# A change to a kernel

A Trainium2 kernel in raw Bass. Each change is traced through the code before it is run; then its result is given, and at the end why.

## The inputs

From the reference program:

~~~python
kernel_name = 'mk_gps_d2_gnn_r16_a771d1'
~~~

The reference program's inputs, by name, type and shape:

~~~text
x: float32 [625, 1024]
src: int32 [20000]
dst: int32 [20000]
edge_type_8: int32 [20000]
L0_gnn_weight: float32 [8, 1024, 1024]
L0_gnn_root: float32 [1024, 1024]
L0_gnn_bias: float32 [1024]
L0_gnn_w_gate: float32 [2048, 1024]
L0_gnn_b_gate: float32 [1024]
L0_mix_Wq: float32 [1024, 1024]
L0_mix_bq: float32 [1024]
L0_mix_Wk: float32 [1024, 1024]
L0_mix_bk: float32 [1024]
L0_mix_Wv: float32 [1024, 1024]
L0_mix_bv: float32 [1024]
L0_mix_Wo: float32 [1024, 1024]
L0_mix_bo: float32 [1024]
L0_ffn_q_nw: float32 [255, 1024]
L0_ffn_q_nb: float32 [255]
L0_ffn_q_w1: float32 [256, 1024, 16]
L0_ffn_q_b1: float32 [256, 16]
L0_ffn_q_w2: float32 [256, 16, 1024]
L0_ffn_q_b2: float32 [256, 1024]
L0_ffn_k_nw: float32 [255, 1024]
L0_ffn_k_nb: float32 [255]
L0_ffn_k_w1: float32 [256, 1024, 16]
L0_ffn_k_b1: float32 [256, 16]
L0_ffn_k_w2: float32 [256, 16, 1024]
L0_ffn_k_b2: float32 [256, 1024]
L0_ffn_v_nw: float32 [255, 1024]
L0_ffn_v_nb: float32 [255]
L0_ffn_v_w1: float32 [256, 1024, 16]
L0_ffn_v_b1: float32 [256, 16]
L0_ffn_v_w2: float32 [256, 16, 1024]
L0_ffn_v_b2: float32 [256, 1024]
L0_ffn_f_nw: float32 [255, 1024]
L0_ffn_f_nb: float32 [255]
L0_ffn_f_w1: float32 [256, 1024, 16]
L0_ffn_f_b1: float32 [256, 16]
L0_ffn_f_w2: float32 [256, 16, 1024]
L0_ffn_f_b2: float32 [256, 1024]
L1_gnn_W: float32 [1024, 1024]
L1_gnn_b: float32 [1024]
L1_mix_Wq: float32 [1024, 1024]
L1_mix_bq: float32 [1024]
L1_mix_Wk: float32 [1024, 1024]
L1_mix_bk: float32 [1024]
L1_mix_Wv: float32 [1024, 1024]
L1_mix_bv: float32 [1024]
L1_mix_Wo: float32 [1024, 1024]
L1_mix_bo: float32 [1024]
L1_ffn_index_b: int32 [128]
L1_ffn_index_t: int32 [128]
L1_ffn_sw1: float32 [512, 1024]
L1_ffn_sb1: float32 [512]
L1_ffn_sw2: float32 [512, 1024]
L1_ffn_sb2: float32 [512]
L1_ffn_sw3: float32 [1024, 512]
L1_ffn_sb3: float32 [1024]
L1_ffn_s_ln_g: float32 [512]
L1_ffn_s_ln_b: float32 [512]
L1_ffn_sg_w: float32 [1, 1024]
L1_ffn_sg_b: float32 [1]
L1_ffn_eg_w: float32 [8, 1024]
L1_ffn_eg_b: float32 [8]
L1_ffn_exp_bias: float32 [8]
L1_ffn_ew1: float32 [8, 512, 1024]
L1_ffn_eb1: float32 [8, 512]
L1_ffn_ew2: float32 [8, 512, 1024]
L1_ffn_eb2: float32 [8, 512]
L1_ffn_ew3: float32 [8, 1024, 512]
L1_ffn_eb3: float32 [8, 1024]
L1_ffn_sel_ln_g: float32 [512]
L1_ffn_sel_ln_b: float32 [512]
~~~

## The kernel

This version passes the check below. Parts that the changes do not touch are left out, as marked.

~~~python
from contextlib import ExitStack
import numpy as np
import concourse.bass as bass
from concourse import mybir
F32 = mybir.dt.float32
BF16 = mybir.dt.bfloat16
F32R = mybir.dt.float32r
I32 = mybir.dt.int32
U32 = mybir.dt.uint32
U16 = mybir.dt.uint16
F16 = mybir.dt.float16
ALU = mybir.AluOpType
ACT = mybir.ActivationFunctionType
AX_X = mybir.AxisListType.X
N = 625
T = 125
NT = N // T
HC = 313
NC2 = 2 * HC
D = 1024
P = 128
KC = D // P
R = 8
# ... lines 24 to 28 left out
LEAVES = 256
LEAF_W = 16
DEPTH = 8
GROUP_LEAVES = P // LEAF_W
GROUPS = LEAVES // GROUP_LEAVES
STEPS = GROUPS + NT - 1
# ... lines 35 to 37 left out
HID = 512
HK = HID // P
RING = 8
# ... lines 41 to 45 left out
COLS = {}
_at = 0
# ... lines 48 to 54 stand in the diff
    _at += _n
NCOLS = _at
# ... lines 57 to 64 stand in the diff
BESIDE = [("q0", m) for m in range(4, 8)] + [("o0", m) for m in range(8)] + [("root", m) for m in range(8)]
def packs_beside(name, m):
    if (name, m) not in BESIDE:
        return range(0)
    at = BESIDE.index((name, m))
    return range(at * PACKS // len(BESIDE), (at + 1) * PACKS // len(BESIDE))
AT, SLOT, JOB = {}, [], {}
def _job(name, i, slot):
    AT[name, i] = len(SLOT)
    JOB.setdefault(name, len(SLOT))
    SLOT.append(slot)
_next = 0
# ... lines 77 to 87 stand in the diff
                     ("coef", 1), ("scat", 8)]):
    for _i in range(_n):
# ... lines 90 to 97 left out
        if (_name, _i) == ("gate_x", 1):
            _job("sums", 0, _next)
# ... lines 100 to 108 stand in the diff
class Count:
    def __init__(self, n=0):
# ... lines 111 to 113 left out
    def next(self, by=1):
        self.n += by
        return self.now()
    def now(self):
        return self.turn + self.n if not isinstance(self.turn, int) else self.n + self.turn
    def before(self, n):
# ... lines 120 to 128 left out
def gps_kernel(nc, x_tok, xT, wts, tree_w, tree_b2, tree_tab, edges, cols, mix_rows, head_rows, tree, ident_in, gate_cols, gate_rows, eb12, eb3,
# ... lines 130 to 132 left out
    with ctx:
# ... lines 134 to 139 left out
        def sem(name):
# ... lines 141 to 147 stand in the diff
        asum = sb("asum", [P, NT, NC2])
        tmp_a = sb("tmp_a", [P, 1024])
        tmp_b = sb("tmp_b", [P, 1024])
        mu = sb("mu", [P, NC2])
        rstd = sb("rstd", [P, NC2])
        ident = sb("ident", [P, P])
        ones = sb("ones", [P, P])
        col = sb("col", [P, NCOLS])
        tree_sb = sb("tree_sb", [P, 2, LEAVES], BF16)
# ... lines 157 to 159 left out
        iota_n = sb("iota_n", [P, NC2])
# ... lines 161 to 163 left out
        def tok(b):
            return big[0:T, b, :].rearrange("p (t d) -> p t d", t=NT)
        X, XN, B2, B3, B4, B5, B6 = (feat(i) for i in range(7))
# ... lines 167 to 207 left out
        def halves(ap):
            return ap.rearrange("p (h c) -> p h c", h=2)
        def pair(j, rows=P):
# ... lines 211 to 213 left out
        product_ready = sem("product_ready")
        psum_free = [sem(f"psum_free{i}") for i in range(PAIRS)]
        operands_ready = sem("operands_ready")
# ... lines 217 to 247 left out
        out_ready = sem("out_ready")
# ... lines 249 to 260 stand in the diff
        xn_back = sem("xn_back")
# ... lines 262 to 284 stand in the diff
        onehot = small[:, 18:26]
# ... lines 286 to 295 left out
        leaf_c = small[0:T, 88:93]
        key_c = small[0:T, 93:98]
        rank_c = small[0:T, 98:103]
        cnt = small[:, 103:105]
        upto = small[:, 105:107]
# ... lines 301 to 306 left out
        mix_rows_sb = [big[0:1, 4, 0:2048], big[0:1, 5, 0:2048]]
        bd = big[:, 6, 3040:3040 + KC * P].rearrange("p (h c) -> p h c", h=KC)
# ... lines 309 to 316 stand in the diff
        moe_x = big[:, 3, 3072:4096].rearrange("p (k m) -> p k m", k=KC)
        hot_tok = big[0:T, 3, 4096:4096 + NT * P].rearrange("p (t m) -> p t m", t=NT)
# ... lines 319 to 333 left out
        def await_taken(eng, n):
            for s in range(PAIRS):
                if uses(n, s):
                    eng.wait_ge(psum_free[s], uses(n, s))
        def await_one(eng, n):
            eng.wait_ge(psum_free[SLOT[n]], uses(n, SLOT[n]) + 1)
# ... lines 340 to 395 left out
        def _(pool):
# ... lines 397 to 418 left out
            pool.dma_start(X, xT).then_inc(x_in, 16)
            await_taken(pool, JOB["ln0_back4"] + 1)
            pool.dma_start(xn_dram, XN).then_inc(xn_spilled, 16)
            pool.wait_ge(xn_rows_spilled, 16)
            await_taken(pool, JOB["kv0"] + KC)
            pool.dma_start(tok(3), xn_rows_dram).then_inc(xn_rows_back, 16)
            await_taken(pool, AT["o0", KC - 1] + 1)
            pool.dma_start(res_dram, X).then_inc(res_spilled, 16)
# ... lines 427 to 431 left out
            def bias_rows(layer):
# ... lines 433 to 489 stand in the diff
            for dst, src in moe_loads:
                pool.dma_start(dst, src).then_inc(rows_in, 16)
        @block.tensor
        def _(pe):
# ... lines 494 to 496 left out
            def mm(o, lhsT, rhs, start, stop, inc=None):
                ins = pe.matmul(o, lhsT, rhs, start=start, stop=stop)
                if inc is not None:
                    ins.then_inc(inc, 1)
                elif held[0]:
                    ins.then_inc(pieces_used, held[0])
                    held[0] = 0
                return ins
            def begin(n=None):
                n = job.n if n is None else n
                if uses(n, SLOT[n]):
                    pe.wait_ge(psum_free[SLOT[n]], job.before(n))
                return ps[SLOT[n]]
            def taken_all():
                await_taken(pe, job.n)
# ... lines 512 to 516 left out
            def feature_major(lhs_rhs, between=()):
                acc = begin(job.n + len(between))
                last = len(lhs_rhs) - 1
                for k, (lhsT, rhs) in enumerate(lhs_rhs):
                    for h in range(2):
                        mm(acc[0:lhsT.free_size(), 512 * h:512 * h + HC], lhsT,
                           rhs[:, HC * h:HC * (h + 1)], k == 0, k == last,
                           product_ready if (k, h) == (last, 1) else None)
                    if k < len(between):
                        count_pack(between[k])
                job.next()
# ... lines 528 to 538 left out
            def weight_block(act, n_out=8, name=None):
                for m in range(n_out):
                    w = next_piece()
                    feature_major([(w[:, P * k:P * (k + 1)], act[:, k, :]) for k in range(KC)],
                                  packs_beside(name, m))
                    held[0] += 1
# ... lines 545 to 585 left out
            def turn_back(b, t):
                acc = begin()
                for k in range(KC):
                    at = 512 * (k // 4) + T * (k % 4)
                    ins = pe.transpose(acc[:, at:at + T], tok(b)[:, t, P * k:P * (k + 1)], ident[0:T, 0:T])
                ins.then_inc(product_ready, 1)
                job.next()
# ... lines 593 to 645 left out
            for r in range(R):
# ... lines 647 to 651 left out
                for m in range(KC):
# ... lines 653 to 657 left out
                    for k in range(KC):
                        for w, part in ((high, 0), (high, 1), (low, 0)):
                            for h in range(2):
                                at = NC2 * k + HC * h
# ... lines 662 to 667 left out
            pe.wait_ge(operands_ready, stage("u"))
# ... lines 669 to 689 stand in the diff
                mm(acc[:, 1:2], tri, cnt[:, 1:2], False, True)
                for lt in range(2):
# ... lines 692 to 708 stand in the diff
                    acc = begin()
# ... lines 710 to 716 left out
                def output(parity, behind):
                    n = job.n - behind
                    pe.wait_ge(psum_free[SLOT[n]], job.before(n) + 1)
# ... lines 720 to 726 left out
                pe.wait_ge(operands_ready, stage(f"plan_{f}"))
# ... lines 728 to 737 left out
                for step in range(LOOPED, STEPS):
                    if step + 1 < STEPS:
# ... lines 740 to 756 stand in the diff
            for t in range(NT):
                await_one(pe, JOB["scores"] + t)
                acc = begin()
                for k in range(NT):
                    at = T * k if k < 4 else 512
                    ins = pe.transpose(acc[0:T, at:at + T], probs[:, t, T * k:T * (k + 1)],
                                       ident[0:T, 0:T])
# ... lines 764 to 780 stand in the diff
            for t in range(NT):
                acc = begin()
                for s in range(NT):
                    at = T * s if s < 4 else 512
                    ins = pe.transpose(acc[0:T, at:at + T], asum[0:T, s, T * t:T * (t + 1)],
                                       ident[0:T, 0:T])
                ins.then_inc(product_ready, 1)
# ... lines 788 to 795 left out
            pe.wait_ge(operands_ready, stage("x_mixed1"))
# ... lines 797 to 881 left out
        def _(act):
# ... lines 883 to 939 left out
            def tree_steps(f):
                func = ACT.Gelu if f == "f" else ACT.Relu
                fi = "qkvf".index(f)
                job = Count(JOB[f"steps_{f}"])
                def hidden(step, parity):
                    g = act.value_load(plan[0:1, fi, 0, bass.ds(step, 1)], min_val=0, max_val=GROUPS - 1)
                    act.wait_ge(product_ready, job.now() + 1)
                    act.activation(hid[:, parity, :], ps[SLOT[job.n]][:, 0:T], func,
                                   bias=col[:, bass.ds(g + COLS[f"{f}_b1"], 1)]).then_inc(from_scalar, 1)
                act.wait_ge(operands_ready, stage(f"plan_{f}"))
                hidden(0, 0)
                job.n += 1
                with act.Fori(0, LOOPED // UNROLL) as i:
                    job.enter(i, 2 * UNROLL)
                    for u in range(UNROLL):
                        hidden(i * UNROLL + (u + 1), (u + 1) % 2)
                        job.n += 2
                job.leave(LOOPED // UNROLL - 1, 2 * UNROLL)
                for step in range(LOOPED + 1, STEPS):
                    hidden(step, step % 2)
                    job.n += 2
# ... lines 961 to 970 stand in the diff
                for t in range(NT + 2):
                    if t < NT:
                        root_of_var(t)
# ... lines 974 to 980 stand in the diff
                act.activation(halves(dst[:, m, :]), halves(out_ready_at(j)[:])[:, :, 0:HC], ACT.Identity,
                               bias=col[:, COLS[bias] + m:COLS[bias] + m + 1]).then_inc(psum_free[SLOT[j]], 1)
            for m in range(KC):
                take_block("gate_x", m, B3, "gate_b")
            await_taken(act, JOB["gate_x"] + KC + 1)
            act.dma_start(gate_dram, B3).then_inc(gate_spilled, 16)
# ... lines 987 to 1009 left out
            for r in range(R):
# ... lines 1011 to 1018 left out
                else:
                    act.wait_ge(counts_done, 1)
                    act.dma_start(B4, res_dram).then_inc(res_back, 16)
                    act.dma_start(B6, xn_dram).then_inc(xn_back, 16)
# ... lines 1023 to 1025 left out
            for k in range(KC):
                act.wait_ge(to_scalar, told.next())
# ... lines 1028 to 1038 stand in the diff
            act.activation(dis, dis, ACT.Sqrt).then_inc(from_scalar, 1)
            mix_tokens(1)
# ... lines 1041 to 1044 left out
            for c in range(HK):
                j = JOB["shared"] + 2 * c
                act.wait_ge(product_ready, j + 1)
                if c >= 2:
                    out_taken(j - 3)
                act.activation(halves((tmp_a, tmp_b)[c % 2][:, 0:NC2]), pair(j), ACT.Silu,
                               bias=col[:, COLS["sb1"] + c:COLS["sb1"] + c + 1]).then_inc(psum_free[SLOT[j]], 1)
# ... lines 1052 to 1070 left out
        def _(v):
            job = Count()
            heard = Count()
            def product(rows=P):
                v.wait_ge(product_ready, job.now() + 1)
                p = pair(job.n, rows)
                job.next()
                return p
            def wide(rows=P):
                v.wait_ge(product_ready, job.now() + 1)
                p = ps[SLOT[job.n]][0:rows, :]
                job.next()
                return p
            def freed():
                return psum_free[SLOT[job.n - 1]]
            def scalar_done():
                v.wait_ge(from_scalar, heard.next())
            def bias(name, k=0):
                return col[:, COLS[name] + k:COLS[name] + k + 1]
# ... lines 1090 to 1190 left out
            def mix_query(layer, m):
                p = product()
                scalar_done()
                at = KC * (2 * layer + 1) + m
                v.scalar_tensor_tensor(halves(B2[:, m, :]), p, shifted[:, at:at + 1],
                                       halves(buffer(m)[:, 0:NC2]), ALU.add, ALU.max).then_inc(freed(), 1)
            def mix_apply(layer):
# ... lines 1198 to 1200 left out
                v.reciprocal(mu[0:HEADS, :], mu[0:HEADS, :]).then_inc(operands_ready, 1)
                for hp in range(KC):
                    v.wait_ge(psum_free[SLOT[job.n]], uses(job.n, SLOT[job.n]) + 1)
# ... lines 1204 to 1234 stand in the diff
                turn = turns[:, 0:GROUPS]
# ... lines 1236 to 1242 stand in the diff
                for k in range(NT - 1):
                    v.scalar_tensor_tensor(spare[k % 2], ends, float(T * (k + 1)), so_far, ALU.is_ge,
# ... lines 1245 to 1254 left out
                v.tensor_tensor(tile, iota_n[0:1, 0:STEPS], group, ALU.subtract)
# ... lines 1256 to 1270 stand in the diff
                def hidden(g, tile, parity):
                    scalar_done()
                    v.scalar_tensor_tensor(hid[:, 2 + parity, :], leaf_sorted[f][:, bass.ds(tile * T, T)],
                                           col[:, bass.ds(g + COLS["row_leaf"], 1)], hid[:, parity, :],
# ... lines 1275 to 1284 stand in the diff
                    heard.enter(i, UNROLL)
                    tile = load(1, i * UNROLL)
                    for u in range(UNROLL):
                        step = i * UNROLL + (u + 1)
                        after = load(1, step)
                        hidden(load(0, step), after, (u + 1) % 2)
                        output(tile)
                        v.drain()
                        tile = after
                job.leave(LOOPED // UNROLL - 1, 2 * UNROLL)
                heard.leave(LOOPED // UNROLL - 1, UNROLL)
                for step in range(LOOPED, STEPS):
                    if step + 1 < STEPS:
# ... lines 1298 to 1312 stand in the diff
            v.tensor_copy(edge_f, edge_i)
# ... lines 1314 to 1479 left out
            for m in range(KC):
# ... lines 1481 to 1485 left out
                v.tensor_tensor(X[:, m, :], B5[:, m, :], B4[:, m, :], ALU.add)
# ... lines 1487 to 1513 stand in the diff
                v.tensor_copy(probs[:, t, HC:N], s[:, 1, 0:N - HC])
# ... lines 1515 to 1520 left out
                v.reciprocal(row_sum[:, t:t + 1], row_sum[:, t:t + 1])
# ... lines 1522 to 1527 stand in the diff
                              p[:, 0:4 * T].rearrange("p (k c) -> p k c", k=4))
                v.tensor_copy(probsT[:, 4, T * t:T * (t + 1)], p[:, 512:512 + T]).then_inc(freed(), 1)
            for m in range(KC):
                add_product(XN, m)
            v.drain()
# ... lines 1533 to 1550 stand in the diff
            norm("ln2", 2)
            v.tensor_reduce(dis, asum[0:T, :, 0:N], AX_X, ALU.add)
# ... lines 1553 to 1563 left out
            ins.then_inc(operands_ready, 1)
# ... lines 1565 to 1727 left out
            v.engine_nop().then_inc(out_ready, 1)
# ... lines 1729 to 1736 left out
def columns(vec):
    return vec.reshape(-1, P).T
def tree_pieces(w1, w2):
    first = by_output(w1.transpose(1, 0, 2).reshape(D, LEAVES * LEAF_W))
    return interleave(first, by_row(w2.reshape(LEAVES * LEAF_W, D)))
def tree_tables():
# ... lines 1743 to 1750 stand in the diff
    return out
def tree_matrix():
    m = np.zeros((LEAVES, LEAVES), np.float32)
    for leaf in range(LEAVES):
        node = 0
        for level in range(DEPTH):
            right = leaf >> (DEPTH - 1 - level) & 1
            m[node, leaf] = 1.0 if right else -1.0
            node = 2 * node + 1 + right
    return m
def kernel(**a):
# ... lines 1762 to 1792 left out
    tables = {k: columns(v) for k, v in parts.items()}
    for f in "qkvf":
        tables[f"{f}_nb"] = columns(padded(a[f"L0_ffn_{f}_nb"]))
# ... lines 1796 to 1801 stand in the diff
    n_edges = a["src"].shape[0]
# ... lines 1803 to 1827 left out
    first = 8 + 8 * R + 16 + 32 + 6
# ... lines 1829 to 1833 left out
~~~

## The check

Each version is built for the chip and then run in the instruction-level simulator with its race detector on. The run must end, and the outputs must be finite and agree with the reference within bounds. A version can fail by a data race, a semaphore race, a deadlock, NaN or inf, wrong values, a read of memory that it has not written, or a refusal by the build. The simulator fills memory that was never written with NaN and refuses most reads of bytes that still belong to an earlier tile.

## Change 1, to the kernel above

~~~diff
--- before.py
+++ after.py
@@ -48,7 +48,7 @@
 for _name, _n in [("gnn0_b", 8), ("gate_b", 8), ("mix0_bq", 8), ("mix0_bo", 8),
                   ("q_nb", 2), ("k_nb", 2), ("v_nb", 2), ("f_nb", 2),
                   ("q_b1", GROUPS), ("k_b1", GROUPS), ("v_b1", GROUPS), ("f_b1", GROUPS),
-                  ("row_leaf", GROUPS),
+                  ("row_leaf", GROUPS), ("rights", 2),
                   ("gnn1_b", 8), ("mix1_bq", 8), ("mix1_bo", 8),
                   ("sb1", 4), ("sb2", 4), ("sb3", 8), ("ln_g", 4), ("ln_b", 4)]:
     COLS[_name] = _at
@@ -57,8 +57,12 @@
 def norm_jobs(name):
     order = ["in0", "in1", "in2", "back0", "in3", "back1", "in4", "back2", "back3", "back4"]
     return [(f"{name}_{k}", 1) for k in order]
-def route_jobs(f):
-    return [(f"nodes_{f}", 2), (f"leaves_{f}", 2), (f"order_{f}", 4)]
+def nodes_job(f):
+    return [(f"nodes_{f}", 2)]
+def leaf_jobs(f):
+    return [(f"leaves_{f}", 2), (f"key_{f}", 1), (f"leafc_{f}", 1), (f"upto_{f}", 1)]
+def order_jobs(f):
+    return [(f"order_{f}", 1), (f"sorted_{f}", 1)]
 def mix_jobs(layer):
     return [(f"k{layer}", 5), (f"v{layer}", 5), (f"kv{layer}", 8), (f"q{layer}", 8), (f"norm{layer}", 1),
             (f"apply{layer}", 16), (f"o{layer}", 8)]
@@ -77,11 +81,13 @@
 for _name, _n in ([(f"ln0_back{_t}", 1) for _t in range(NT)] + [("gate_x", 8)] + mix_jobs(0) + [("root", 8)]
                   + [(f"{k}{r}", n) for r in range(R) for k, n in (("cnt", 1), ("agg", 8), ("rel", 8))]
                   + [("gate", 8)]
-                  + norm_jobs("ln1") + route_jobs("q") + route_jobs("k") + route_jobs("v")
-                  + [("sort_q", 8), ("steps_q", 2 * STEPS), ("sort_k", 8), ("steps_k", 2 * STEPS),
-                     ("turn_q", 8), ("sort_v", 8), ("steps_v", 2 * STEPS), ("turn_k", 8)]
-                  + [("scores", 5), ("probsT", 5), ("att", 8), ("tokB", 5)] + route_jobs("f")
-                  + [("sort_f", 8), ("steps_f", 2 * STEPS), ("turn_f", 8)]
+                  + norm_jobs("ln1") + nodes_job("q") + nodes_job("k") + leaf_jobs("q") + nodes_job("v") + order_jobs("q")
+                  + leaf_jobs("k") + leaf_jobs("v") + order_jobs("k") + order_jobs("v")
+                  + [("sort_q", NT), ("steps_q", 2 * STEPS), ("sort_k", NT), ("steps_k", 2 * STEPS),
+                     ("turn_q", NT), ("sort_v", NT), ("steps_v", 2 * STEPS), ("turn_k", NT)]
+                  + [("scores", 5), ("probsT", 5), ("att", 8), ("tokB", 5)]
+                  + nodes_job("f") + leaf_jobs("f") + order_jobs("f")
+                  + [("sort_f", NT), ("steps_f", 2 * STEPS), ("turn_f", NT)]
                   + norm_jobs("ln2") + [("adjT", 5), ("rowsum", 1), ("agg_l1", 8), ("gcn", 8)] + mix_jobs(1)
                   + norm_jobs("ln3") + [("shared", 8), ("lns", 2), ("so", 8), ("gather", 1),
                      ("moe_sel", 1), ("onehotT", 1), ("eb3", 1), ("exp", 4 * EXPERTS), ("hit", 1),
@@ -100,9 +106,9 @@
             _next = (_next + 1) % PAIRS
 def uses(n, slot):
     return SLOT[:n].count(slot)
-ROUTE_STAGES = ("cnt", "pos", "cmp", "plan")
-STAGES = (["norm0", "u", "x_mixed"] + [f"{k}_{f}" for f in "qkv" for k in ROUTE_STAGES]
-          + ["post_q", "post_k", "y"] + [f"{k}_f" for k in ROUTE_STAGES] + ["post_f", "x_ffn0", "adj", "norm1m", "x_mixed1", "sh", "gather", "onehot"]
+STAGES = (["norm0", "u", "x_mixed", "perm_q", "passed_q", "plan_q", "found_q"]
+          + [f"{k}_{f}" for f in "kv" for k in ("perm", "passed", "plan")] + ["found_k", "found_v"]
+          + ["y", "y_rows"] + [f"{k}_f" for k in ("perm", "passed", "plan", "found")] + ["x_ffn0", "adj", "norm1m", "x_mixed1", "sh", "gather", "onehot"]
           + [f"z{e}" for e in range(EXPERTS)] + ["scatter"])
 def stage(name):
     return STAGES.index(name) + 1
@@ -141,7 +147,7 @@
             return ctx.enter_context(nc.semaphore(name))
         x_dram, res_dram, xn_dram = (nc.dram_tensor(n, (P, KC, NC2), F32).ap()
                                      for n in ("x_spill", "residual_spill", "xn_spill"))
-        in_dram = {f: nc.dram_tensor(f"sorted_in_{f}", (N, D), F32).ap() for f in "qkvf"}
+        rows_dram = {k: nc.dram_tensor(f"rows_{k}", (N, D), F32).ap() for k in ("xn", "y")}
         out_dram = {f: nc.dram_tensor(f"sorted_out_{f}", (N, D), F32).ap() for f in "qkvf"}
         big = sb("big", [P, 7, 5120])
         ring = [sb(f"ring{i}", [P, 1024]) for i in range(RING)]
@@ -249,12 +255,11 @@
         out_done = sem("out_done")
         tables_in = sem("tables_in")
         x_spilled = sem("x_spilled")
-        scattered = sem("scattered")
-        sorted_in = sem("sorted_in")
-        out_stored = sem("out_stored")
-        rows_back = [sem(f"rows_back{t}") for t in range(NT)]
-        b2_in = [sem(f"b2_in{u}") for u in range(2)]
-        b2_used = sem("b2_used")
+        rows_stored = {k: sem(f"rows_stored_{k}") for k in ("xn", "y")}
+        sorted_in = {f: sem(f"sorted_in_{f}") for f in "qkvf"}
+        b2_in = {f: sem(f"b2_in_{f}") for f in "qkvf"}
+        out_stored = {f: sem(f"out_stored_{f}") for f in "qkvf"}
+        rows_back = {f: sem(f"rows_back_{f}") for f in "qkvf"}
         x_back = sem("x_back")
         gate_back = sem("gate_back")
         res_back = sem("res_back")
@@ -262,23 +267,28 @@
         shared = sb("hid_plan_heads", [P, 1024])
         hid = shared[:, 0:4 * T].rearrange("p (a t) -> p a t", a=4)
         plan = shared[0:1, 512:512 + 8 * STEPS].bitcast(I32).rearrange("p (f a s) -> p f a s", f=4, a=2)
+        order_i = shared[:, 808:828].bitcast(I32).rearrange("p (f t) -> p f t", f=4)
         head_of = shared[0:HEADS, :]
         rank_i = sb("rank_i", [P, 4, NT], I32)
         leaf_i = sb("leaf_i", [P, 4, NT], I32)
-        route = big[:, 5, :]
-        mask = route[:, 0:2 * NC2].rearrange("p (a n) -> p a n", a=2)
-        signs = route[:, 1280:1280 + NC2].bitcast(BF16).rearrange("p (a n) -> p a n", a=2)
-        key_row = route[:, 2048:2048 + NC2]
-        passed = route[:, 2800:2800 + NC2].bitcast(BF16).rearrange("p (a n) -> p a n", a=2)
-        meet = route[0:1, 3500:3500 + STEPS * (GROUPS - 1)].rearrange("p (i g) -> p i g", i=STEPS)
+        route = {f: big[:, 4 if f == "k" else 5, :] for f in "qkvf"}
+        mask = {f: route[f][:, 0:NC2].bitcast(BF16).rearrange("p (a n) -> p a n", a=2) for f in "qkvf"}
+        signs = {f: route[f][:, 640:640 + NC2].bitcast(BF16).rearrange("p (a n) -> p a n", a=2) for f in "qkvf"}
+        passed = {f: route[f][:, 1280:1280 + NC2].bitcast(BF16).rearrange("p (a n) -> p a n", a=2) for f in "qkvf"}
+        key_row = {f: route[f][:, 1920:1920 + NC2] for f in "qkvf"}
+        perm = {f: route[f][0:T, 2560:2560 + NT * HC].bitcast(BF16).rearrange("p (t n) -> p t n", t=NT)
+                for f in "qkvf"}
+        id_cols = {f: route[f][0:T, 4200:4208].bitcast(BF16)[:, 0:3 * NT].rearrange("p (t c) -> p t c", t=NT)
+                   for f in "qkvf"}
+        meet = big[0:1, 6, 0:STEPS * (GROUPS - 1)].rearrange("p (i g) -> p i g", i=STEPS)
         tab = big[:, 6, 1280:1280 + 512]
         tri = tab[:, 0:P]
-        leaf_wide = tab[:, P:3 * P].rearrange("p (a c) -> p a c", a=2)
+        leaf_wide = tab[:, P:2 * P].bitcast(BF16).rearrange("p (a c) -> p a c", a=2)
         below = tab[:, 3 * P:3 * P + 2 * GROUPS].rearrange("p (a g) -> p a g", a=2)
         ones_bf = tab[:, 448:512].bitcast(BF16)
-        leaf_sorted = {"q": big[:, 6, 0:NC2], "k": big[:, 6, 640:640 + NC2], "v": mu[:], "f": mu[:]}
-        out_tok = {"q": tok(5), "k": tok(0), "v": tok(5), "f": tok(5)}
-        out_flat = {"q": big[0:T, 5, :], "k": big[0:T, 0, :], "v": big[0:T, 5, :], "f": big[0:T, 5, :]}
+        leaf_sorted = {"q": mu[:], "k": rstd[:], "v": tmp_a[:, 0:NC2], "f": mu[:]}
+        out_slot = {"q": 0, "k": 2, "v": 5, "f": 2}
+        back_slot = {"q": 0, "k": 2, "v": 0, "f": 3}
         token_id = small[:, 0:NT]
         dis = small[0:T, 5:5 + NT]
         leaf_less = small[:, 10:18]
@@ -309,8 +319,8 @@
         key_sum = big[:, 6, 4064:4064 + KC * HEADS].rearrange("p (h c) -> p h c", h=KC)
         head_sums = big[:, 6, 3040:4192]
         k_tok, v_tok = (tok(2), tok(3)), (tok(3), tok(4))
-        probs = big[0:T, 5, 0:NT * NC2].rearrange("p (t n) -> p t n", t=NT)
-        probsT = big[0:T, 4, 0:NT * NC2].rearrange("p (t n) -> p t n", t=NT)
+        probs = big[0:T, 4, 0:NT * NC2].rearrange("p (t n) -> p t n", t=NT)
+        probsT = big[0:T, 2, 0:NT * NC2].rearrange("p (t n) -> p t n", t=NT)
         adjT = big[0:T, 3, 0:NT * NC2].rearrange("p (t n) -> p t n", t=NT)
         sh = big[:, 3, 0:HK * NC2].rearrange("p (k n) -> p k n", k=HK)
         sh_sq = big[:, 5, 0:HK * NC2].rearrange("p (k n) -> p k n", k=HK)
@@ -433,57 +443,67 @@
                 pool.wait_ge(rows_free, layer + 1)
                 pool.dma_start(mix_rows_sb[layer], mix_rows[layer:layer + 1, :]).then_inc(rows_in, 16)
                 pool.dma_start(head_of, head_rows).then_inc(rows_in, 16)
-            def scatter(f):
+            def rows_out(k, b):
+                pool.dma_start(rows_dram[k].rearrange("(t p) d -> p t d", p=T), tok(b)
+                               ).then_inc(rows_stored[k], 16)
+            def gather_sorted(f):
                 fi = "qkvf".index(f)
-                pool.wait_ge(operands_ready, stage(f"pos_{f}"))
                 for t in range(NT):
                     pool.indirect_dma_start(
-                        in_dram[f], bass.IndirectOffsetOnAxis(ap=rank_i[0:T, fi, t:t + 1].bitcast(U32), axis=0),
-                        tok(2)[:, t, 0:D], None).then_inc(scattered, 16)
-                pool.wait_ge(scattered, 16 * NT * (fi + 1))
-            def load_sorted(f):
-                pool.dma_start(tok(3)[:, :, 0:D], in_dram[f].rearrange("(t p) d -> p t d", p=T)
-                               ).then_inc(sorted_in, 16)
+                        tok(3)[:, t, :], None, rows_dram["y" if f == "f" else "xn"],
+                        bass.IndirectOffsetOnAxis(ap=order_i[0:T, fi, t:t + 1].bitcast(U32), axis=0)
+                    ).then_inc(sorted_in[f], 16)
+            def gather_b2(f):
+                fi = "qkvf".index(f)
+                for t in range(NT):
+                    pool.indirect_dma_start(
+                        tok(out_slot[f])[:, t, :], None, tree_b2[fi],
+                        bass.IndirectOffsetOnAxis(ap=leaf_i[0:T, fi, t:t + 1].bitcast(U32), axis=0)
+                    ).then_inc(b2_in[f], 16)
             def rows_to_tokens(f):
                 fi = "qkvf".index(f)
-                await_taken(pool, JOB[f"steps_{f}"] + 2 * STEPS)
-                pool.dma_start(out_dram[f].rearrange("(t p) d -> p t d", p=T), out_tok[f]
-                               ).then_inc(out_stored, 16)
-                pool.wait_ge(out_stored, 16 * (fi + 1))
-                if f in "kv":
-                    before = "turn_q" if f == "k" else "turn_k"
-                    await_taken(pool, JOB[before] + 8)
+                for t in range(NT):
+                    await_one(pool, JOB[f"steps_{f}"] + min(2 * (GROUPS + t), 2 * STEPS - 1))
+                    pool.dma_start(out_dram[f][T * t:T * (t + 1), :], tok(out_slot[f])[:, t, :]
+                                   ).then_inc(out_stored[f], 16)
+                pool.wait_ge(out_stored[f], 16 * NT)
                 for t in range(NT):
                     pool.indirect_dma_start(
-                        tok(2)[:, t, 0:D], None, out_dram[f],
+                        tok(back_slot[f])[:, t, :], None, out_dram[f],
                         bass.IndirectOffsetOnAxis(ap=rank_i[0:T, fi, t:t + 1].bitcast(U32), axis=0)
-                    ).then_inc(rows_back[t], 16)
-                    at = fi * NT + t
-                    if at >= 2:
-                        pool.wait_ge(b2_used, at - 1)
-                    pool.indirect_dma_start(
-                        (tmp_a, tmp_b)[at % 2][0:T, :], None, tree_b2[fi],
-                        bass.IndirectOffsetOnAxis(ap=leaf_i[0:T, fi, t:t + 1].bitcast(U32), axis=0)
-                    ).then_inc(b2_in[at % 2], 16)
+                    ).then_inc(rows_back[f], 16)
             pool.wait_ge(operands_ready, stage("x_mixed"))
             pool.dma_start(x_dram, X).then_inc(x_spilled, 16)
             pool.dma_start(tab, tree_tab).then_inc(tables_in, 16)
-            scatter("q")
-            load_sorted("q")
-            scatter("k")
-            scatter("v")
-            await_taken(pool, JOB["sort_q"] + 8)
-            load_sorted("k")
+            await_taken(pool, JOB["ln1_back4"] + 1)
+            rows_out("xn", 2)
+            pool.wait_ge(operands_ready, stage("found_q"))
+            pool.wait_ge(rows_stored["xn"], 16)
+            gather_sorted("q")
+            pool.wait_ge(x_spilled, 16)
+            gather_b2("q")
+            pool.wait_ge(operands_ready, stage("found_k"))
+            gather_b2("k")
+            await_taken(pool, JOB["sorted_v"] + 1)
+            gather_b2("v")
+            await_taken(pool, JOB["sort_q"] + NT)
+            gather_sorted("k")
             rows_to_tokens("q")
-            await_taken(pool, JOB["sort_k"] + 8)
-            load_sorted("v")
+            await_taken(pool, JOB["sort_k"] + NT)
+            gather_sorted("v")
             rows_to_tokens("k")
+            await_taken(pool, JOB["turn_q"] + NT)
+            rows_to_tokens("v")
+            await_taken(pool, JOB["att"] + 8)
             pool.dma_start(X, x_dram).then_inc(x_back, 16)
-            rows_to_tokens("v")
-            pool.wait_ge(operands_ready, stage("y"))
             pool.dma_start(tab, tree_tab).then_inc(tables_in, 16)
-            scatter("f")
-            load_sorted("f")
+            pool.wait_ge(operands_ready, stage("y_rows"))
+            rows_out("y", 2)
+            pool.wait_ge(rows_stored["y"], 16)
+            pool.wait_ge(operands_ready, stage("found_f"))
+            gather_sorted("f")
+            gather_b2("f")
+            await_taken(pool, JOB["sort_f"] + NT)
             rows_to_tokens("f")
             bias_rows(1)
             pool.wait_ge(rows_free, 3)
@@ -669,21 +689,21 @@
             weight_block(B2)
             pe.wait_ge(operands_ready, stage("x_mixed"))
             norm("ln1", 2)
-            def route_ffn(f):
-                weight_block(XN, 2)
-                taken_all()
+            def route_leaves(f):
+                for nt in range(2):
+                    await_one(pe, JOB[f"nodes_{f}"] + nt)
                 for lt in range(2):
-                    feature_major([(tree_sb[:, nt, P * lt:P * (lt + 1)], signs[:, nt, :])
+                    feature_major([(tree_sb[:, nt, P * lt:P * (lt + 1)], signs[f][:, nt, :])
                                    for nt in range(2)])
-                taken_all()
-                feature_major([(leaf_wide[:, lt, :], mask[:, lt, :]) for lt in range(2)])
+                for lt in range(2):
+                    await_one(pe, JOB[f"leaves_{f}"] + lt)
+                feature_major([(leaf_wide[:, lt, :], mask[f][:, lt, :]) for lt in range(2)])
                 acc = begin()
                 for t in range(NT):
                     for lt in range(2):
-                        mm(acc[0:T, t:t + 1], mask[:, lt, T * t:T * (t + 1)], leaf_wide[:, lt, 0:1],
+                        mm(acc[0:T, t:t + 1], mask[f][:, lt, T * t:T * (t + 1)], leaf_wide[:, lt, 0:1],
                            lt == 0, lt == 1, product_ready if (t, lt) == (NT - 1, 1) else None)
                 job.next()
-                pe.wait_ge(operands_ready, stage(f"cnt_{f}"))
                 acc = begin()
                 mm(acc[:, 0:1], tri, cnt[:, 0:1], True, True)
                 mm(acc[:, 1:2], ones[:], cnt[:, 0:1], True, False)
@@ -692,17 +712,19 @@
                     mm(acc[0:1, 512:512 + GROUPS], cnt[:, lt:lt + 1], below[:, lt, :], lt == 0, lt == 1,
                        product_ready if lt else None)
                 job.next()
-                pe.wait_ge(operands_ready, stage(f"cmp_{f}"))
-                feature_major([(ones_bf, passed[:, lt, :]) for lt in range(2)])
+            def route_order(f):
+                pe.wait_ge(operands_ready, stage(f"perm_{f}"))
+                acc = begin()
+                for s in range(NT):
+                    for t in range(NT):
+                        mm(acc[0:T, 3 * s:3 * s + 3], perm[f][:, t, T * s:T * (s + 1)], id_cols[f][:, t, :],
+                           t == 0, t == NT - 1, product_ready if (s, t) == (NT - 1, NT - 1) else None)
+                job.next()
+                pe.wait_ge(operands_ready, stage(f"passed_{f}"))
+                feature_major([(ones_bf, passed[f][:, lt, :]) for lt in range(2)])
             def turn_rows(b):
-                for m in range(KC):
-                    acc = begin()
-                    for t in range(NT):
-                        at = T * t if t < 4 else 512
-                        ins = pe.transpose(acc[:, at:at + T], tok(b)[:, t, P * m:P * (m + 1)],
-                                           ident[0:T, 0:T])
-                    ins.then_inc(product_ready, 1)
-                    job.next()
+                for t in range(NT):
+                    turn_back(b, t)
             def tree_steps(f):
                 fi = "qkvf".index(f)
                 def hidden(step):
@@ -740,17 +762,24 @@
                         hidden(step + 1)
                     output(step % 2, 2)
             pe.wait_ge(tables_in, 16)
+            weight_block(XN, 2)
+            weight_block(XN, 2)
+            route_leaves("q")
+            weight_block(XN, 2)
+            route_order("q")
+            route_leaves("k")
+            route_leaves("v")
+            route_order("k")
+            route_order("v")
             for f in "qkv":
-                route_ffn(f)
-            for f in "qkv":
-                pe.wait_ge(sorted_in, 16 * ("qkv".index(f) + 1))
+                if f == "v":
+                    pe.wait_ge(rows_back["q"], 16 * NT)
+                    turn_rows(back_slot["q"])
+                pe.wait_ge(sorted_in[f], 16 * NT)
                 turn_rows(3)
                 tree_steps(f)
-                if f == "k":
-                    pe.wait_ge(operands_ready, stage("post_q"))
-                    turn_rows(2)
-            pe.wait_ge(operands_ready, stage("post_k"))
-            turn_rows(2)
+            pe.wait_ge(rows_back["k"], 16 * NT)
+            turn_rows(back_slot["k"])
             taken_all()
             for t in range(NT):
                 feature_major([(B6[:, k, T * t:T * (t + 1)], B3[:, k, :]) for k in range(KC)])
@@ -764,17 +793,20 @@
                 ins.then_inc(product_ready, 1)
                 job.next()
             taken_all()
+            pe.wait_ge(rows_back["v"], 16 * NT)
             for m in range(KC):
-                feature_major([(tok(2)[:, t, P * m:P * (m + 1)], probsT[:, t, :]) for t in range(NT)])
+                feature_major([(tok(0)[:, t, P * m:P * (m + 1)], probsT[:, t, :]) for t in range(NT)])
             pe.wait_ge(operands_ready, stage("y"))
             to_token_major(XN)
             pe.wait_ge(tables_in, 32)
-            route_ffn("f")
-            pe.wait_ge(sorted_in, 64)
+            weight_block(XN, 2)
+            route_leaves("f")
+            route_order("f")
+            pe.wait_ge(sorted_in["f"], 16 * NT)
             turn_rows(3)
             tree_steps("f")
-            pe.wait_ge(operands_ready, stage("post_f"))
-            turn_rows(2)
+            pe.wait_ge(rows_back["f"], 16 * NT)
+            turn_rows(back_slot["f"])
             pe.wait_ge(operands_ready, stage("x_ffn0"))
             norm("ln2", 2)
             pe.wait_ge(operands_ready, stage("adj"))
@@ -961,10 +993,9 @@
             def root_of_var(t, of=ln_scale):
                 act.wait_ge(to_scalar, told.next())
                 act.activation(of[t % 2], of[t % 2], ACT.Sqrt).then_inc(from_scalar, 1)
-            def take_back(name, t):
-                j = JOB[f"{name}_back{t}"]
+            def take_turned(j, dst, t):
                 p = out_ready_at(j)
-                act.activation(XN[:, :, T * t:T * (t + 1)].rearrange("p (h k) n -> p h k n", h=2),
+                act.activation(dst[:, :, T * t:T * (t + 1)].rearrange("p (h k) n -> p h k n", h=2),
                                halves(p[:])[:, :, 0:4 * T].rearrange("p h (k n) -> p h k n", k=4),
                                ACT.Copy).then_inc(psum_free[SLOT[j]], 1)
             def norm(name, twice=False):
@@ -974,7 +1005,7 @@
                         if twice:
                             root_of_var(t)
                     if t >= 2:
-                        take_back(name, t - 2)
+                        take_turned(JOB[f"{name}_back{t - 2}"], XN, t - 2)
             norm("ln0")
             def take_block(name, m, dst, bias):
                 j = AT[name, m]
@@ -1028,11 +1059,20 @@
                 act.activation(B3[:, k, :], B2[:, k, :], ACT.Tanh).then_inc(from_scalar, 1)
             norm("ln1", twice=True)
             for f in "qkv":
+                if f == "v":
+                    for t in range(NT):
+                        take_turned(JOB["turn_q"] + t, B6, t)
+                for t in range(NT):
+                    take_turned(JOB[f"sort_{f}"] + t, B4, t)
                 tree_steps(f)
+            for t in range(NT):
+                take_turned(JOB["turn_k"] + t, B3, t)
             for t in range(NT):
                 act.wait_ge(to_scalar, told.next())
                 act.activation(probs[:, t, 0:N], probs[:, t, 0:N], ACT.Exp, bias=row_max[:, t:t + 1],
                                scale=D ** -0.5, accum_out=row_sum[:, t:t + 1]).then_inc(from_scalar, 1)
+            for t in range(NT):
+                take_turned(JOB["sort_f"] + t, B4, t)
             tree_steps("f")
             norm("ln2")
             act.wait_ge(to_scalar, told.next())
@@ -1204,31 +1244,37 @@
                     job.next()
                     v.tensor_tensor(halves(B2[:, hp, :]), product(), halves(buffer(hp)[:, 0:NC2]),
                                     ALU.mult).then_inc(freed(), 1)
-            def route_ffn(f):
+            def route_signs(f):
+                assert job.n == JOB[f"nodes_{f}"]
+                v.tensor_scalar(halves(signs[f][:, 0, :]), product(), bias(f"{f}_nb", 0), 0.0, ALU.add,
+                                ALU.is_gt)
+                first = freed()
+                v.tensor_scalar(halves(signs[f][:, 1, :]), product(), bias(f"{f}_nb", 1), 0.0, ALU.add,
+                                ALU.is_gt)
+                v.drain()
+                v.memset(signs[f][:, :, N:NC2], 0.5).then_inc(freed(), 1)
+                v.engine_nop().then_inc(first, 1)
+            def route_leaves(f):
                 fi = "qkvf".index(f)
-                for nt in range(2):
-                    v.tensor_scalar(halves(tmp_a[:, 0:NC2]), product(), bias(f"{f}_nb", nt), 0.0,
-                                    ALU.add, ALU.is_gt)
-                    v.drain()
-                    v.tensor_scalar(signs[:, nt, :], tmp_a[:, 0:NC2], 2.0, -1.0, ALU.mult,
-                                    ALU.add).then_inc(freed(), 1)
-                    v.drain()
                 for lt in range(2):
-                    v.tensor_scalar(halves(mask[:, lt, :]), product(), float(DEPTH), None,
-                                    ALU.is_equal).then_inc(freed(), 1)
-                v.drain()
-                v.tensor_reduce(cnt, mask[:, :, 0:N], AX_X, ALU.add).then_inc(operands_ready, 1)
-                v.scalar_tensor_tensor(halves(key_row), product(), 1024.0, halves(iota_n[:]), ALU.mult,
+                    v.tensor_scalar(halves(mask[f][:, lt, :]), product(), bias("rights", lt), 0.0,
+                                    ALU.is_equal, ALU.add,
+                                    accum_out=cnt[:, lt:lt + 1]).then_inc(freed(), 1)
+                v.scalar_tensor_tensor(halves(key_row[f]), product(), 1024.0, halves(iota_n[:]), ALU.mult,
                                        ALU.add).then_inc(freed(), 1)
+                v.tensor_copy(id_cols[f][:, :, 0], token_id[0:T, 0:1].broadcast_to([T, NT]))
+                v.tensor_copy(id_cols[f][:, :, 1], iota_n[0:T, 0:NT])
                 v.tensor_copy(leaf_c, wide(T)[:, 0:NT]).then_inc(freed(), 1)
                 v.drain()
+                v.tensor_copy(id_cols[f][:, :, 2], leaf_c)
                 v.scalar_tensor_tensor(key_c, leaf_c, 1024.0, token_id[0:T, :], ALU.mult, ALU.add)
-                v.tensor_copy(leaf_i[0:T, fi, :], leaf_c)
                 v.drain()
                 for t in range(NT):
-                    v.tensor_scalar(tmp_b[0:T, 0:N], key_row[0:T, 0:N], key_c[:, t:t + 1], 0.0,
+                    v.tensor_scalar(perm[f][:, t, 0:N], key_row[f][0:T, 0:N], key_c[:, t:t + 1], 0.0,
                                     ALU.is_lt, ALU.add, accum_out=rank_c[:, t:t + 1])
-                    v.drain()
+                v.drain()
+                for t in range(NT):
+                    v.tensor_scalar(perm[f][:, t, :], iota_n[0:T, :], rank_c[:, t:t + 1], None, ALU.is_equal)
                 v.tensor_copy(rank_i[0:T, fi, :], rank_c).then_inc(operands_ready, 1)
                 p = wide()
                 v.tensor_copy(upto, p[:, 0:2])
@@ -1236,7 +1282,7 @@
                 v.tensor_copy(turn, p[0:1, 512:512 + GROUPS]).then_inc(freed(), 1)
                 v.drain()
                 for lt in range(2):
-                    ins = v.tensor_scalar(passed[:, lt, :], iota_n[:], upto[:, lt:lt + 1], None, ALU.is_ge)
+                    ins = v.tensor_scalar(passed[f][:, lt, :], iota_n[:], upto[:, lt:lt + 1], None, ALU.is_ge)
                 ins.then_inc(operands_ready, 1)
                 ends, spare = turn, [turns[:, GROUPS:2 * GROUPS], turns[:, 2 * GROUPS:3 * GROUPS]]
                 so_far = iota_n[0:1, 0:GROUPS]
@@ -1256,15 +1302,22 @@
                 v.drain()
                 v.tensor_copy(plan[:, fi, :, :], turns[:, 0:2 * STEPS].rearrange(
                     "p (a i) -> p a i", a=2)).then_inc(operands_ready, 1)
+            def route_order(f):
+                fi = "qkvf".index(f)
+                assert job.n == JOB[f"order_{f}"]
+                found = wide(T)[:, 0:3 * NT].rearrange("p (t c) -> p t c", t=NT)
+                v.tensor_copy(leaf_i[0:T, fi, :], found[:, :, 2])
+                v.tensor_copy(key_c, found[:, :, 0])
+                v.drain()
+                v.scalar_tensor_tensor(key_c, found[:, :, 1], float(T), key_c, ALU.mult,
+                                       ALU.add).then_inc(freed(), 1)
+                v.drain()
+                v.tensor_copy(order_i[0:T, fi, :], key_c).then_inc(operands_ready, 1)
                 v.tensor_copy(halves(leaf_sorted[f]), product()).then_inc(freed(), 1)
                 v.drain()
-            def take_turned(dst):
-                for m in range(KC):
-                    p = wide()
-                    v.tensor_copy(dst[:, m, 0:4 * T], p[:, 0:4 * T])
-                    v.tensor_copy(dst[:, m, 4 * T:N], p[:, 512:512 + T]).then_inc(freed(), 1)
             def tree_steps(f):
                 fi = "qkvf".index(f)
+                out_rows = big[0:T, out_slot[f], :]
                 def load(which, step):
                     return v.value_load(plan[0:1, fi, which, bass.ds(step, 1)], min_val=0,
                                         max_val=(GROUPS, NT)[which] - 1)
@@ -1275,10 +1328,10 @@
                                            ALU.is_equal, ALU.mult).then_inc(psum_free[SLOT[job.n]], 1)
                     job.next()
                 def output(tile):
-                    acc = out_flat[f][:, bass.ds(tile * D, D)]
+                    acc = out_rows[:, bass.ds(tile * D, D)]
                     v.tensor_tensor(acc, wide(T), acc, ALU.add).then_inc(freed(), 1)
-                v.memset(out_flat[f], 0.0)
-                v.drain()
+                assert job.n == JOB[f"steps_{f}"]
+                v.wait_ge(b2_in[f], 16 * NT)
                 hidden(load(0, 0), load(1, 0), 0)
                 with v.Fori(0, LOOPED // UNROLL) as i:
                     job.enter(i, 2 * UNROLL)
@@ -1298,15 +1351,6 @@
                         hidden(load(0, step + 1), load(1, step + 1), (step + 1) % 2)
                     output(load(1, step))
                     v.drain()
-            def add_b2(f):
-                fi = "qkvf".index(f)
-                for t in range(NT):
-                    at = fi * NT + t
-                    v.wait_ge(rows_back[t], 16 * (fi + 1))
-                    v.wait_ge(b2_in[at % 2], 16 * (at // 2 + 1))
-                    row = tok(2)[:, t, 0:D]
-                    v.tensor_tensor(row, row, (tmp_a, tmp_b)[at % 2][0:T, :], ALU.add).then_inc(b2_used, 1)
-                v.drain()
             v.memset(ones[:], 1.0).then_inc(ones_ready, 1)
             v.memset(no_record, -1.0).then_inc(blank_ready, 1)
             v.wait_ge(edges_in, 32)
@@ -1487,27 +1531,25 @@
             v.drain()
             v.engine_nop().then_inc(operands_ready, 1)
             norm("ln1", 2, twice=True)
-            for f in "qkv":
-                route_ffn(f)
-            take_turned(B4)
+            route_signs("q")
+            route_signs("k")
+            route_leaves("q")
+            route_signs("v")
+            route_order("q")
+            route_leaves("k")
+            route_leaves("v")
+            route_order("k")
+            route_order("v")
+            job.next(NT)
             tree_steps("q")
-            take_turned(B4)
-            v.wait_ge(x_spilled, 16)
+            job.next(NT)
             tree_steps("k")
-            add_b2("q")
-            v.engine_nop().then_inc(operands_ready, 1)
-            take_turned(B6)
-            take_turned(B4)
-            v.wait_ge(out_stored, 16)
+            job.next(2 * NT)
+            v.wait_ge(product_ready, JOB["sort_v"] + NT)
+            v.memset(B3[:, :, N:NC2], 0.0)
             tree_steps("v")
-            add_b2("k")
-            v.engine_nop().then_inc(operands_ready, 1)
-            v.memset(B3[:, :, N:NC2], 0.0)
-            v.drain()
-            take_turned(B3)
-            add_b2("v")
-            v.wait_ge(out_stored, 48)
-            v.memset(big[0:T, 4, :], 0.0)
+            job.next(NT)
+            assert job.n == JOB["scores"]
             for t in range(NT):
                 s = product(T)
                 v.tensor_copy(probs[:, t, 0:HC], s[:, 0, :])
@@ -1522,6 +1564,7 @@
                 v.drain()
                 v.tensor_scalar(probs[:, t, 0:N], probs[:, t, 0:N], row_sum[:, t:t + 1], None,
                                 ALU.mult).then_inc(freed(), 1)
+            v.memset(probsT[:, :, N:NC2], 0.0)
             for t in range(NT):
                 p = wide(T)
                 v.tensor_copy(probsT[:, 0:4, T * t:T * (t + 1)],
@@ -1533,18 +1576,18 @@
             v.engine_nop().then_inc(operands_ready, 1)
             take_token_major(2)
             v.drain()
-            route_ffn("f")
-            take_turned(B4)
-            tree_steps("f")
+            v.engine_nop().then_inc(operands_ready, 1)
+            route_signs("f")
+            route_leaves("f")
+            route_order("f")
             v.wait_ge(x_back, 16)
             for k in range(KC):
                 v.tensor_tensor(X[:, k, :], X[:, k, :], XN[:, k, :], ALU.add)
-            add_b2("f")
-            v.engine_nop().then_inc(operands_ready, 1)
-            for k in range(KC):
-                p = wide()
-                v.tensor_tensor(X[:, k, 0:4 * T], p[:, 0:4 * T], X[:, k, 0:4 * T], ALU.add)
-                v.tensor_tensor(X[:, k, 4 * T:N], p[:, 512:512 + T], X[:, k, 4 * T:N],
+            job.next(NT)
+            tree_steps("f")
+            for t in range(NT):
+                rows = X[:, :, T * t:T * (t + 1)].rearrange("p (h k) n -> p h k n", h=2)
+                v.tensor_tensor(rows, halves(wide())[:, :, 0:4 * T].rearrange("p h (k n) -> p h k n", k=4), rows,
                                 ALU.add).then_inc(freed(), 1)
             v.drain()
             v.engine_nop().then_inc(operands_ready, 1)
@@ -1743,8 +1786,11 @@
     leaf = np.arange(P)
     out = np.zeros((P, 512), np.float32)
     out[:, 0:P] = leaf[:, None] <= leaf[None, :]
+    wide = out[:, P:2 * P].copy().view(np.uint16)
     for lt in range(2):
-        out[:, P * (lt + 1):P * (lt + 2)] = (leaf + P * lt)[:, None]
+        wide[:, P * lt:P * (lt + 1)] = ((leaf + P * lt).astype(np.float32).view(np.uint32) >> 16)[:, None]
+    out[:, P:2 * P] = wide.view(np.float32)
+    for lt in range(2):
         out[:, 3 * P + GROUPS * lt:3 * P + GROUPS * (lt + 1)] = (
             (leaf + P * lt)[:, None] < GROUP_LEAVES * (np.arange(GROUPS) + 1))
     out.view(np.uint32)[:, 448:512] = 0x3F803F80
@@ -1796,6 +1842,7 @@
         tables[f"{f}_b1"] = columns(a[f"L0_ffn_{f}_b1"].reshape(-1))
     tables["row_leaf"] = (np.arange(P)[:, None] // LEAF_W
                           + GROUP_LEAVES * np.arange(GROUPS)[None, :]).astype(np.float32)
+    tables["rights"] = columns((tree_matrix() > 0).sum(0).astype(np.float32))
     cols = np.concatenate([tables[n] for n in COLS], 1)
     xT = np.concatenate([a["x"].T, np.zeros((D, NC2 - N), a["x"].dtype)], 1)
     xT = xT.reshape(KC, P, NC2).transpose(1, 0, 2)
~~~

### Trace

1. The diff in order.
   - `COLS`: adds "rights", 2 columns.
   - Job lists: routing is split into nodes, leaf and order jobs. Sort and turn go from 8 to NT=5 jobs.
   - `STAGES`: renamed and reordered.
   - DRAM and semaphores: `rows_dram` replaces `in_dram`; sorted_in, b2_in, out_stored and rows_back become one per f.
   - Buffers: `order_i`; `route` in slot 5 (k in slot 4), with bf16 mask, signs, passed and perm; `meet` in slot 6; `leaf_sorted` in mu, rstd, tmp_a, mu; new out and back slots; probs in slot 4, probsT in slot 2.
   - Pool: gathers sorted rows and b2 rows, and stores each output tile separately.
   - PE: route_leaves, route_order, token-tile turns.
   - ACT: takes the turned rows.
   - Vector: 0/1 signs, one-hot perm, no add_b2, a new X sum.
   - Host: bf16 leaf table and the rights table.

2. Leaf test. Signs are now 0/1 and the tree matrix is ±1. The product equals the number of right turns only if every right node gives 1 and every left node gives 0, so the match is unique. Does the pad column match some leaf, for instance leaf 0 with rights 0? The pad is 0.5, giving (rights-lefts)/2, which equals rights only when rights = -lefts. With eight levels that cannot be. `cnt` by `accum_out` over 626 columns is therefore right.

3. Table layout. `leaf_wide` is P:2P as bf16, 256 elements; the host fills 256 uint16 and puts them back as 128 floats. Leaves up to 255 are exact in bf16. `below` still starts at 384 and ends at 448. Both operands of the leaf product are bf16. "rights" is `columns` of a 256-vector, [P,2], and the host concatenates by the names in `COLS`. `col` grows by 8 bytes a partition.

4. Order product. `perm` has a 1 at (token, rank); `id_cols` holds p (at most 124), t (0..4) and the leaf, all exact in bf16. The product over t gives rows by rank: token, tile, leaf. `key_c = tile*125 + token` is the source row. `leaf_i` is now by rank, which suits b2 rows preloaded into sorted accumulators. Extents: perm ends at 2560+1565=4125, id_cols at 4208, key_row at 2546. The scratch use of perm is drained before the one-hot overwrites it. Three-column groups follow each other in one bank; a later start clears bits, not data (the Trainium skill, PSUM), so finished columns stay.

5. Stages. Vector increments perm, passed, plan for q; found_q; the three for k; the three for v; found_k; found_v; y; y_rows; the three for f; found_f; x_ffn0. `STAGES` has that order. The removed `cnt_` wait: PE now does `await_one` on both leaves jobs, whose increment rides on the instruction that writes `cnt`. It closes. For signs, the second nodes job is released by the memset after the drain and the first by the later nop, so PE sees all of signs.

6. Job order. PE issues nodes q, nodes k, leaf q (2+1+1+1), nodes v, order q (1+1), leaf k, leaf v, order k, order v. Vector consumes the same sequence, and its asserts agree. After that: sort_q is skipped with 5; steps_q; 5; steps_k; 10 for turn_q and sort_v; steps_v; 5 for turn_k; scores. ACT takes exactly the skipped jobs, in order, and none touches `from_scalar`.

7. Slot reuse in routing. signs_v overwrites signs_q in slot 5 once product nodes_v is ready, which PE issues after route_leaves q; matmuls complete in order (the Trainium skill, TensorE). mask, perm, passed and id_cols of v come after vector has consumed sorted_q, hence after PE's reads. k lives in slot 4. `meet` is 36*31=1116 words, below the table at 1280.

8. Pool, first half. `rows_out("xn", 2)` follows ln1_back4 and its completion is awaited before any gather. b2 for q goes to slot 0 after `x_spilled`, and the ln1 reads of X are over. b2 for k goes to slot 2 after rows_stored. b2 for v goes to slot 5 after sorted_v is taken, so all slot 5 routing reads are done. order_i words 808:828 lie above plan's end at 800. Each gather semaphore counts 5*16=80 and is waited at its full count.

9. Early stores: can tile t still change? Jobs run h0, h1, o0, h2, o1, ..., so output s has index 2s+2, and the last, s=35, has 71. The code has tile = step - group with group at most 31, so tile t ends no later than step 31+t, index 64+2t = 2*(32+t). For t=0 that is 64; t=2, 68; t=4, min(72,71)=71. Later outputs hit higher tiles only. The premise holds at both ends.

10. Return rows. q goes back to slot 0 after out_stored q is complete. k returns to slot 2 likewise. v returns to slot 0 after turn_q is taken. f returns to slot 3 after sort_f is taken. PE waits rows_back at 80 before each use. Cycle check: PE sort_k needs gather k, which pool issues after sort_q and before waiting on steps_q. Gather v needs only sort_k beyond steps_q. PE turn_q follows steps_k and needs rows of q, which pool has sent. No cycle appears.

11. ACT takes. B4 for sort_q overlays the k routing; order_v has passed on PE by then. B4 for sort_k is written after product_ready of sort_k, after PE's reads in steps_q. The wait before PE's first hidden product lies in the left-out, unchanged lines 728 to 737. B6 for turn_q overlays the table, whose readers are finished. B3's pad memset waits for sort_v+5, when tok(3) has been read; ACT writes the other columns later. Scores wait `taken_all`.

12. Attention. probs in slot 4 follows the PE reads of B4. probsT in slot 2 follows turn_k, and its pad column is set by the memset ahead of the copies. tok(0) holds v, with rows_back awaited. X is reloaded after att is taken, and the table in slot 6 then too. take_token_major(2) comes after PE's probsT reads. Slot 5 for f: v's rows were stored before rows_back v, which PE awaited.

13. Operand legality. The last X sum has three free dims, PSUM for one input and SBUF for the other and the output; the Trainium skill names three 3-D patterns for this layout, which fits if partitions are not counted. The `accum_out` over a two-dim stream goes to fp32 cnt; no printed line contradicts it. Semaphores: 11 removed, 18 added. The full total cannot be formed.

14. Weighing. No fault was found. The riskiest new access is the store of an accumulator tile while later steps still write the same buffer; `min(2 * (GROUPS + t), 2 * STEPS - 1)` closes it. The remaining doubt is in left-out lines and in builder rules for the new shapes. The forecast is a pass.

Verdict before the run: it passes the check (chance of passing: 77 in 100).

### Result

The version passed the check. It also gave the right result on a Trainium2 chip.

## Why change 1 passed

A near version failed with a data race:

~~~text
RaceCondition: Single-core race (core 0)
READ(big) without proper synchronization with prior op WRITE(big) which is DVE instruction #1372, but this READ is only synchronized with DVE instructions through #1371.
Prior Instruction I-21475 : DVE Memset wait:S[product_ready]>=609 out=[dt.float32@big_set+15985:[[35840, 128], [626, 8]]] mode=Const constant=0 
Current Instruction I-11205 :  PE Matmult out=[dt.float32@pair2_set+512:[[1024, 125], [1, 313]]] in=[dt.float32@big_set+15673:[[35840, 128], [1, 313]], dt.float32@big_set+30720:[[35840, 128], [1, 125]]] start_tensor_calc=True stop_tensor_calc=False tile_size=(128, 128) tile_position=(0, 0) 
~~~

From that version to this one:

~~~diff
--- before.py
+++ after.py
@@ -1546,7 +1546,7 @@
             tree_steps("k")
             job.next(2 * NT)
+            v.wait_ge(product_ready, JOB["sort_v"] + NT)
+            v.memset(B3[:, :, N:NC2], 0.0)
             tree_steps("v")
-            v.wait_ge(product_ready, JOB["turn_k"] + 1)
-            v.memset(B3[:, :, N:NC2], 0.0)
             job.next(NT)
             assert job.n == JOB["scores"]
~~~

The delicate place is column 625 of `B3`, which ACT's `take_turned` never writes and which the scores product reads through `B3[:, k, :]`. Vector fills it with `v.memset(B3[:, :, N:NC2], 0.0)`, and no semaphore is attached to that instruction.

The near version put the memset after `tree_steps("v")`, behind `JOB["turn_k"] + 1`. The next thing Vector does there is wait for a scores product, so no Vector increment lies between the memset and PE's read. PE's `taken_all()` sees only ACT's releases of turn_k and Vector's earlier ones. The message names this pair: a write at 15985 = 3*5120 + 625, and a matmul reading 313 words from 15673, which end at 15985. It is synchronized through DVE #1371, one short of memset #1372.

In the passing version the memset stands before `tree_steps("v")`. That routine's `output` carries `.then_inc(freed(), 1)` and drains follow, and PE's `taken_all()` awaits those releases before the scores. The rule, taken from message and code, is that a write without its own semaphore counts as ordered before a consumer on another engine only if a later awaited increment of its engine covers it.

The earlier place is itself safe because `v.wait_ge(product_ready, JOB["sort_v"] + NT)` holds the memset until PE has finished turning `tok(3)`, which shares slot 3.

The trace in hindsight. The forecast was right. Step 11 touched the deciding place but closed only half of it. It showed that the memset waits until `tok(3)` has been read, and then wrote "Scores wait `taken_all`" without asking which Vector increment after the memset that call awaits. The releases inside `tree_steps("v")` are the answer. Step 14 ranked the accumulator store as riskiest, not this column.

The recounts hold: 71 for the last output, 1116 words for `meet`, 800 for plan's end, 11 semaphores removed and 18 added. The pass settles step 13's doubts about semaphore count and operand shapes for the build, and the chip run gave the right result. Step 11 rested partly on left-out lines for PE's first hidden product.

To carry over. When a padding write without its own semaphore is moved relative to a consumer on another engine, find the later increment of the writing engine that the consumer awaits; check that as well as the wait protecting the old contents.
